# A change to a kernel

A Trainium2 kernel in raw Bass. Each change is traced through the code before it is run; then its result is given, and at the end why.

## The inputs

From the reference program:

~~~python
kernel_name = 'mk_gnn_preln_d4_gnn_r32_636da7'
~~~

The reference program's inputs, by name, type and shape:

~~~text
x: float32 [3125, 32]
src: int32 [100000]
dst: int32 [100000]
edge_attr_3: float32 [100000, 3]
edge_attr_32: float32 [100000, 32]
edge_weight: float32 [100000]
L0_gnn_u: float32 [1, 8]
L0_gnn_W1: float32 [128, 64]
L0_gnn_b1: float32 [128]
L0_gnn_gamma: float32 [128]
L0_gnn_beta: float32 [128]
L0_gnn_W2: float32 [32, 128]
L0_gnn_b2: float32 [32]
L1_gnn_w1: float32 [1, 64]
L1_gnn_b1: float32 [64]
L1_gnn_w2: float32 [64, 384]
L1_gnn_b2: float32 [384]
L3_gnn_gammas: float32 [3, 32]
L3_gnn_betas: float32 [3, 32]
~~~

## The kernel

This version passes the check below. Parts that the changes do not touch are left out, as marked.

~~~python
from contextlib import ExitStack
from math import sqrt
import concourse.bass as bass
from concourse import mybir
ALU = mybir.AluOpType
ACT = mybir.ActivationFunctionType
F32 = mybir.dt.float32
BF16 = mybir.dt.bfloat16
I32 = mybir.dt.int32
AX = mybir.AxisListType.X
P = 128
NODES, EDGES, FEAT = 3125, 100000, 32
NA = -(-NODES // P)
NP = NA * P
LAST = NODES - (NA - 1) * P
CH = -(-EDGES // (16 * P)) * 16
STEPS = CH // 4
PAIRS = CH // 2
PARTS = (2, 4)
HI = [-(-NA // n) for n in PARTS]
A_LO = 13
KEPT = 9
RING = NA - KEPT
HID0, HID1 = 128, 64
MSG = 34
ROW = 96
ZERO_PIECES = 20
BEHIND = 3
FULL = 28
TOGETHER = STEPS - BEHIND + 4 * FULL
EARLY = TOGETHER + 3 * (STEPS // 4 - FULL)
NCOL = [(n, min(512, NP - n)) for n in range(0, NP, 512)]
EPS = 1e-5
ALPHA = 0.9
BIG = NP * NP
def ds(start, size):
    if isinstance(start, int):
        return slice(start, start + size)
    return bass.ds(start, size)
def gnn_program(nc, x_in, src_in, dst_in, srcT_in, dstT_in, ea3_in, ea32_in, ew_in, ewT_in,
                w1T_in, b1_in, gamma_in, beta_in, w2T_in, b2_in, l1w1_in, l1b1_in, l1w2_in, l1b2_in,
                gam3_in, bet3_in, out):
    with ExitStack() as ctx:
        def sb(name, shape, dt=F32):
            return ctx.enter_context(nc.sbuf_tensor(name, shape, dt))
        def sem(name):
            return ctx.enter_context(nc.semaphore(name))
        adj_w = nc.dram_tensor("adj_w", [BIG + 2 * P, 1], F32, kind="Internal").ap()
        adj_c = nc.dram_tensor("adj_c", [BIG + 2 * P, 1], F32, kind="Internal").ap()
        keys_dram = nc.dram_tensor("keys_dram", [CH, P], F32, kind="Internal").ap()
        feat_dram = nc.dram_tensor("feat_dram", [NP, ROW], F32, kind="Internal").ap()
# ... lines 52 to 56 left out
        spare = sb("spare", [P, 2])
        ones_bf = sb("ones_bf", [P, 1], BF16)
        ones_f = sb("ones_f", [P, P])
        zero_bf = sb("zero_bf", [P, 512], BF16)
        valid = sb("valid", [P, NA])
        kept = sb("kept", [P, KEPT, NP])
        kept_all = kept[:, :, :].rearrange("p k n -> p (k n)")
        placed = [0]
        def edge(*dims, dt=F32, parts=P):
            n = 1
            for d in dims:
                n *= d
            words = n // 2 if dt == BF16 else n
            lo = placed[0]
            placed[0] += words
            assert placed[0] <= KEPT * NP
            v = kept_all[0:parts, lo:lo + words]
            if dt != F32:
                v = v.bitcast(dt)
            if len(dims) == 1:
                return v
            names = ["d%d" % i for i in range(len(dims))]
            return v.rearrange("p (%s) -> p %s" % (" ".join(names), " ".join(names)), **dict(zip(names, dims)))
        src_i = edge(CH, dt=I32)
# ... lines 81 to 90 left out
        sc_idx = edge(CH)
        sc_val = edge(PAIRS, 2, 2)
        add_to = sb("add_to", [P, 2, 2], I32)
        add_val = sb("add_val", [P, 2, 2, 2])
        count_to = sb("count_to", [P, 2], I32)
        count_val = sb("count_val", [P, 2])
        late_idx = sb("late_idx", [P, 2 * (PAIRS - EARLY)])
        late_val = sb("late_val", [P, PAIRS - EARLY, 2])
        pause = sb("pause", [1, 4])
        take_from = sb("take_from", [P, 2, 4], I32)
# ... lines 101 to 109 left out
        gath = edge(2, 4, ROW)
# ... lines 111 to 130 left out
        zn = sb("zn", [P, NA, FEAT])
# ... lines 132 to 136 left out
        fsum = sb("fsum", [P, 6, FEAT])
        bnst = sb("bnst", [P, len(NCOL), 6])
        bnagg = sb("bnagg", [P, 6])
        zring = sb("zring", [P, 8, FEAT])
        big = sb("big", [P, 4, NP])
        zeros = big[:, 0, :]
# ... lines 143 to 155 left out
        prod_all = prod[:, :, :, :].rearrange("p q k n -> p (q k n)")
        srcT = prod_all[0:112, 0:7 * P].bitcast(I32)
# ... lines 158 to 160 left out
        aggT = prod_all[:, 0:NP]
        ps = ctx.enter_context(nc.psum_tensor("ps", [P, 8, 512], F32))
# ... lines 163 to 165 left out
        s_zeroed = sem("adj_zeroed")
# ... lines 167 to 175 left out
        s_gath = [sem(f"gath{q}") for q in range(2)]
# ... lines 177 to 181 left out
        s_idx = sem("scatter_rows_ready")
        s_addto = sem("add_rows_placed")
        s_addval = sem("add_values_placed")
        s_cntto = sem("count_rows_placed")
        s_cntval = sem("count_values_placed")
        s_late = sem("late_counts_kept")
        s_take = sem("gather_rows_placed")
        s_aw = sem("adj_w_added")
        s_ac = sem("adj_c_added")
# ... lines 191 to 200 left out
        s_terms = sem("terms_ready")
# ... lines 202 to 217 left out
        s_z = sem("z_ready")
        s_zr = sem("zring_ready")
        s_blk = [sem(f"adj_block{q}") for q in range(4)]
        s_kept = sem("kept_blocks")
        s_mm = sem("block_used")
        s_aggc = sem("agg_copied")
        s_agga = sem("agg_copied_act")
        s_turn = sem("agg_turned")
        s_fs = sem("feature_sums")
        s_fsp = sem("feature_sums_in_psum")
        s_fin = sem("result_ready")
        s_out = sem("out_stored")
        def steps(eng, body):
            for s in range(2):
                body(s, s, 0)
            with eng.Fori(1, STEPS // 2 - 1) as t:
                for q in range(2):
                    body(t * 2 + q, q, t)
            for s in range(STEPS - 2, STEPS):
                body(s, s % 2, s // 2)
        def first(s, n=2):
            return isinstance(s, int) and s < n
        def is_last(s, n=1):
            return isinstance(s, int) and s >= STEPS - n
        def part_sums(n, part, width, rows=None):
            per_bank = PARTS[n] // 2
            c0 = part % per_bank * HI[n] * width
            return ps[:, part // per_bank, c0:c0 + (HI[n] if rows is None else rows) * width]
        block = ctx.enter_context(nc.Block())
        @block.sync
        def _(sp):
# ... lines 249 to 266 left out
            def load_keys(d, q):
                if not first(d):
                    sp.wait_ge(s_gap, 2 * (d - 1))
                row = keys_dram[ds(2 * d, 2), :].rearrange("(o c) p -> o (c p)", o=1)
                sp.dma_start(keyrow[:, q, :], row.broadcast_to([P, 2 * P])).then_inc(s_krow[q], 16)
            def load0(s, q, t):
                load_keys(s, q)
                if not first(s):
                    sp.wait_ge(s_prod[0], 4 * (s - 1))
                sp.dma_start(attr[:, q, :, :].rearrange("p k f -> p (k f)"),
                             ea32_in[:, ds(s * (4 * FEAT), 4 * FEAT)]).then_inc(s_attr[q], 16)
            steps(sp, load0)
            sp.wait_ge(s_table, 1)
            sp.dma_start(feat_dram.rearrange("(a b) r -> b a r", b=P), table).then_inc(s_feat, 16)
            def load1(s, q, t):
                load_keys(s + STEPS, q)
                if not first(s):
                    sp.wait_ge(s_hid, s - 1)
                row = ewT_in[ds(4 * s, 4), :].rearrange("(o c) p -> o (c p)", o=1)
                sp.dma_start(wrow[:, q, :], row.broadcast_to([HID1, 4 * P])).then_inc(s_wrow[q], 16)
            steps(sp, load1)
            sp.wait_ge(s_aw, 32 * PAIRS)
            sp.wait_ge(s_ac, 32 * EARLY)
            sp.wait_ge(s_late, 1)
            sp.wait_ge(s_feat, 16)
            sp.wait_ge(s_sum[1], CH)
            def load_round(r, adj):
                for i in range(RING):
                    if i >= 12:
                        sp.wait_ge(s_mm, r * NA + (i + KEPT - 3))
                    elif i >= 4 or not first(r, 1):
                        sp.wait_ge(s_mm, r * NA + (i - 3))
                    m = i if i < RING // 2 else i + KEPT
                    sp.dma_start(big[:, i % 4, :], adj[m * P:(m + 1) * P, :]).then_inc(s_blk[i % 4], 16)
            for layer, sums in enumerate((adj_w, adj_c)):
                adj = sums[0:BIG, :].rearrange("(s d) o -> s (d o)", d=NP)
                if layer == 1:
                    sp.wait_ge(s_ac, 32 * PAIRS)
                    sp.wait_ge(s_mm, 2 * NA + RING // 2 + KEPT)
                for c in range(KEPT):
                    m = RING // 2 + c
                    sp.dma_start(kept[:, c, :], adj[m * P:(m + 1) * P, :]).then_inc(s_kept, 16)
                load_round(3 * layer, adj)
                with sp.Fori(3 * layer + 1, 3 * layer + 3) as r:
                    load_round(r, adj)
# ... lines 312 to 317 left out
        def _(pool):
            pool.memset(zeros, 0.0).then_inc(s_zero, 1)
            pool.memset(ident[:, :], 0.0).then_inc(s_const, 1)
            pool.memset(earlier[:, :], 1.0).then_inc(s_const, 1)
# ... lines 322 to 329 left out
            pool.iota(iota_b[:, :], [[1, PARTS[1] * P]], base=0, channel_multiplier=0,
                      allow_small_or_imprecise_dtypes=True).then_inc(s_const, 1)
            pool.iota(iota_a[:, :], [[1, HI[0]]], base=0, channel_multiplier=0,
                      allow_small_or_imprecise_dtypes=True).then_inc(s_const, 1)
            pool.iota(spare[:, :], [[P, 2]], base=BIG, channel_multiplier=1,
                      allow_small_or_imprecise_dtypes=True).then_inc(s_const, 1)
            last_entry = pool.to_reg(BIG + 2 * P - 1)
            last_node = pool.to_reg(NP - 1)
            def snap(v):
                return v if isinstance(v, int) else pool.snap(v)
            def hold_for_waits(n):
                pool.tensor_tensor(pause[:, n:n + 1], spare[0:1, 0:1], spare[0:1, 1:2], ALU.add)
            def add_pair(d, q, kinds=(0, 1)):
                ready, landed = snap(d + 1), snap(d * 32)
                idx, val = sc_idx[:, ds(2 * d, 2)], sc_val[:, ds(d, 1), :, :].rearrange("p d v j -> p (d v) j")
                pool.wait_ge(s_idx, ready)
                pool.tensor_copy(add_to[:, q, :], idx).then_inc(s_addto, 1)
                pool.tensor_copy(add_val[:, q, :, :], val).then_inc(s_addval, 1)
                pool.wait_ge(s_addto, ready)
                pool.wait_ge(s_addval, ready)
                for v in kinds:
                    adj, done = ((adj_c, s_ac), (adj_w, s_aw))[v]
                    if not first(d, 1):
                        pool.wait_ge(done, landed)
                    hold_for_waits(v)
                    for j in range(2):
                        pool.indirect_dma_start(adj, bass.IndirectOffsetOnAxis(ap=add_to[:, q, j:j + 1], axis=0),
                                                add_val[:, q, v, j:j + 1], None, bounds_check=last_entry,
                                                compute_op=ALU.add).then_inc(done, 16)
            def add_counts(d, idx, val):
                n = d - TOGETHER
                placed, landed = snap(n + 1), snap(d * 32)
                pool.wait_ge(s_ac, landed)
                pool.tensor_copy(count_to[:, :], idx).then_inc(s_cntto, 1)
                pool.tensor_copy(count_val[:, :], val).then_inc(s_cntval, 1)
                pool.wait_ge(s_cntto, placed)
                pool.wait_ge(s_cntval, placed)
                hold_for_waits(3)
                for j in range(2):
                    pool.indirect_dma_start(adj_c, bass.IndirectOffsetOnAxis(ap=count_to[:, j:j + 1], axis=0),
                                            count_val[:, j:j + 1], None, bounds_check=last_entry,
                                            compute_op=ALU.add).then_inc(s_ac, 16)
            pool.wait_ge(s_zeroed, 16 * (2 * ZERO_PIECES + 2))
            add_pair(0, 0)
            with pool.Fori(0, (STEPS - BEHIND - 1) // 2) as t:
                add_pair(t * 2 + 1, 1)
                add_pair(t * 2 + 2, 0)
            pool.wait_ge(s_feat, 16)
            def gather(s, q):
                taken = snap(s + 1)
                if not first(s):
                    pool.wait_ge(s_terms, snap(2 * (s - 1)))
                pool.tensor_copy(take_from[:, q, :], src_i[:, ds(4 * s, 4)]).then_inc(s_take, 1)
                pool.wait_ge(s_take, taken)
                hold_for_waits(2)
                for k in range(4):
                    pool.indirect_dma_start(gath[:, q, k, :], None, feat_dram,
                                            bass.IndirectOffsetOnAxis(ap=take_from[:, q, k:k + 1], axis=0),
                                            bounds_check=last_node).then_inc(s_gath[q], 16)
            gather(0, 0)
            def four_steps(t, counts):
                for k in range(4):
                    s, q = t * 4 + k, k % 2
                    if not is_last(s):
                        gather(s + 1, 1 - q)
                    add_pair(s + (STEPS - BEHIND), 1 - q, (0, 1) if counts == 4 else (1,))
                    if k < counts < 4:
                        c = t * 3 + (STEPS - BEHIND + FULL + k)
                        add_counts(c, sc_idx[:, ds(2 * c, 2)],
                                   sc_val[:, ds(c, 1), 0, :].rearrange("p d j -> p (d j)"))
            four_steps(0, 4)
            with pool.Fori(1, FULL) as t:
                four_steps(t, 4)
            with pool.Fori(FULL, STEPS // 4 - 1) as t:
                four_steps(t, 3)
            four_steps(STEPS // 4 - 1, 3)
            for d in range(PAIRS - BEHIND, PAIRS):
                add_pair(d, d % 2, (1,))
            pool.wait_ge(s_late, 1)
            with pool.Fori(0, PAIRS - EARLY) as i:
                add_counts(i + EARLY, late_idx[:, ds(2 * i, 2)], late_val[:, ds(i, 1), :].rearrange("p d j -> p (d j)"))
        @block.scalar
        def _(act):
            act.wait_ge(s_zero, 1)
            act.wait_ge(s_keysd, 16)
            for adj in (adj_w, adj_c):
                act.dma_start(adj[BIG:BIG + 2 * P, :].rearrange("(p c) o -> p (c o)", p=P),
                              zeros[:, 0:2]).then_inc(s_zeroed, 16)
            def zero_piece(t, adj):
                act.dma_start(adj[ds(t * (BIG // ZERO_PIECES), BIG // ZERO_PIECES), :]
                              .rearrange("(p i c) o -> p i (c o)", p=P, i=2),
                              zeros[:, 0:BIG // ZERO_PIECES // P // 2].unsqueeze(1)
                              .broadcast_to([P, 2, BIG // ZERO_PIECES // P // 2])).then_inc(s_zeroed, 16)
            for t in range(2):
                for adj in (adj_w, adj_c):
                    zero_piece(t, adj)
            ln = [0]
            def std():
                ln[0] += 1
                act.wait_ge(s_var, ln[0])
                act.activation(st[:, 3, :], st[:, 2, :], ACT.Sqrt).then_inc(s_std, 1)
# ... lines 431 to 434 left out
            def compare(d, q):
                act.wait_ge(s_krow[q], d * 8 - q * 8 + 16)
                if not first(d, 1):
                    act.wait_ge(s_same, d)
                for i in range(2):
                    act.activation(key_gap[:, i, :], keyrow[:, q, :], ACT.Square, scale=-1.0,
                                   bias=key[:, ds(2 * d + i, 1)]).then_inc(s_gap, 1)
                act.wait_ge(s_gap, 2 * d + 2)
                if not first(d):
                    act.wait_ge(s_ded, d - 1)
                act.activation(same[:, q, :, :], key_gap[:, :, :], ACT.Relu, scale=-1.0,
                               bias=1.0).then_inc(s_same, 1)
            def onehots(n, s, q, bcol):
                wide = PARTS[n] * P
                if not first(s, 1):
                    act.wait_ge(s_oh[n], s)
                for k in range(4):
                    act.activation(dist2[:, k, 0:wide], iota_b[:, 0:wide], ACT.Square, scale=-1.0,
                                   bias=bcol[:, ds(4 * s + k, 1)]).then_inc(s_dist[n], 1)
                act.wait_ge(s_dist[n], 4 * (s + 1))
                if not first(s):
                    act.wait_ge(s_sum[n], 4 * (s - 1))
                act.activation(onehot[:, q, :, 0:wide], dist2[:, :, 0:wide], ACT.Relu, scale=-1.0,
                               bias=1.0).then_inc(s_oh[n], 1)
            act.wait_ge(s_edge, 1)
            def phase0(s, q, t):
                compare(s, q)
                onehots(0, s, q, b_src)
            for q in range(2):
                phase0(q, q, 0)
            with act.Fori(1, ZERO_PIECES - 1) as t:
                for q, adj in enumerate((adj_w, adj_c)):
                    zero_piece(t + 1, adj)
# ... lines 468 to 479 left out
            def phase1(s, q, t):
                compare(s + STEPS, q)
                act.wait_ge(s_wrow[q], 16 * (t + 1))
                if not first(s):
                    act.wait_ge(s_rad, 2 * (s - 1))
                act.activation(hidT[0:HID1, q, :], wrow[:, q, :], ACT.Relu, scale=l1w1[:, 0:1],
                               bias=l1b1[:, 0:1]).then_inc(s_hid, 1)
                if not first(s):
                    act.wait_ge(s_prod[1], 4 * (s - 1))
                act.activation(res[:, q, :, 40:41], wt[:, ds(4 * s, 4)].unsqueeze(2), ACT.Copy).then_inc(s_wcol, 1)
                onehots(1, s, q, b_dst)
            steps(act, phase1)
# ... lines 492 to 495 left out
            for r in range(6):
                act.wait_ge(s_z, r + 1)
                def copy_z(i, half):
                    if not first(i, 1):
                        act.wait_ge(s_mm, NA * r + 8 * i + 4 * half - 4)
                    act.activation(zring[:, 4 * half:4 * half + 4, :], zn[:, ds(8 * i + 4 * half, 4), :],
                                   ACT.Copy).then_inc(s_zr, 1)
                copy_z(0, 0)
                copy_z(0, 1)
                with act.Fori(1, NA // 8) as i:
                    copy_z(i, 0)
                    copy_z(i, 1)
                act.wait_ge(s_mm, NA * r + 20)
                act.activation(zring[:, 0:1, :], zn[:, NA - 1:NA, :], ACT.Copy).then_inc(s_zr, 1)
                act.wait_ge(s_mm, NA * (r + 1))
                for n in (1, 3, 5, 6):
                    c0, w = NCOL[n]
                    act.activation(aggT[:, c0:c0 + w], ps[:, n, 0:w], ACT.Copy).then_inc(s_agga, 1)
                if r == 2:
                    std()
                if r >= 3:
                    act.wait_ge(s_var, 4 + r)
                    act.activation(fsum[:, 3, :], fsum[:, 2, :], ACT.Sqrt).then_inc(s_std, 1)
        @block.tensor
        def _(pe):
            def open_banks(banks):
                for n in banks:
                    mm = pe.matmul(ps[:, n, :], zero_bf[:, 0:P], zero_bf[:, :], start=True, stop=True,
                                   skip_group_check=True)
                return mm
# ... lines 526 to 539 left out
            def scatter(n, s, q, k, width):
                pe.wait_ge(s_oh[n], s + 1)
                pe.wait_ge(s_prod[n], 4 * s + k + 1)
                for part in range(PARTS[n]):
                    mm = pe.matmul(part_sums(n, part, width), onehot[:, q, k, part * P:(part + 1) * P],
                                   prod[:, q, k, 0:HI[n] * width], start=False, stop=False, skip_group_check=True)
                mm.then_inc(s_sum[n], 1)
# ... lines 547 to 549 left out
            def phase0(s, q, t):
                merge(s, q)
                for k in range(4):
                    scatter(0, s, q, k, FEAT)
# ... lines 554 to 574 left out
            def radial(s, q, g):
                pe.wait_ge(s_hid, s + 1)
                if not first(s, 1):
                    pe.wait_ge(s_terms, 2 * s - 1 + g)
                for k in (2 * g, 2 * g + 1):
                    mm = pe.matmul(ps[:, 4 + k, 0:384], hidT[:, q, k * P:(k + 1) * P], w2mix[:, :],
                                   start=True, stop=True)
                mm.then_inc(s_rad, 1)
# ... lines 583 to 585 left out
            def phase1(s, q, t):
                merge(s + STEPS, q)
                if not is_last(s):
                    for g in range(2):
                        radial(s + 1, 1 - q, g)
                for k in range(4):
                    scatter(1, s, q, k, MSG)
            steps(pe, phase1)
            def spmm_round(r, norm):
                pe.wait_ge(s_z, r + 1)
                def block_times_z(m, values):
                    pe.wait_ge(s_zr, r * 7 + (m // 4 + 1))
                    g = 32 * (m % 4)
                    for n, (c0, w) in enumerate(NCOL):
                        mm = pe.matmul(ps[g:g + 32, n, 0:w], zring[:, m % 8, :], values[:, c0:c0 + w],
                                       start=(m < 4), stop=(m >= NA - 4), skip_group_check=True)
                    mm.then_inc(s_mm, 1)
                def ring_block(i):
                    m = i if i < RING // 2 else i + KEPT
                    pe.wait_ge(s_blk[i % 4], r * (RING // 4 * 16) + (i // 4 + 1) * 16)
                    block_times_z(m, big[:, i % 4, :])
                for i in range(RING // 2):
                    ring_block(i)
                pe.wait_ge(s_kept, 16 * KEPT * (2 if norm else 1))
                for c in range(KEPT):
                    block_times_z(RING // 2 + c, kept[:, c, :])
                for i in range(RING // 2, RING):
                    ring_block(i)
                for a in range(NA):
                    if a in (0, 8, 16):
                        pe.wait_ge(s_aggc, r * 3 + (a // 8 + 1))
                    if a in (4, 12, 20, 24):
                        pe.wait_ge(s_agga, r * 4 + {4: 1, 12: 2, 20: 3, 24: 4}[a])
                    bank, col = (7, a) if a < 16 else (0, a - 16)
                    mm = pe.matmul(ps[:, bank, col * FEAT:(col + 1) * FEAT], aggT[:, a * P:(a + 1) * P],
                                   stack_id[:, :], start=True, stop=True)
                mm.then_inc(s_turn, 1)
                if norm:
                    for i in range(2):
                        pe.wait_ge(s_fs, r * 2 - 6 + i + 1)
                        pe.matmul(ps[:, 1, i * FEAT:(i + 1) * FEAT], ones_f[:, :], fsum[:, 0, :],
                                  start=True, stop=True).then_inc(s_fsp, 1)
            with pe.Fori(0, 3) as r:
# ... lines 629 to 632 left out
        def _(dve):
            chain = [0]
            def link(ins):
                chain[0] += 1
                ins.then_inc(s_dve, 1)
                dve.wait_ge(s_dve, chain[0])
            def over_f(t):
                return t.unsqueeze(2).broadcast_to([P, NA, FEAT])
            def over_a(t):
                return t.unsqueeze(1).broadcast_to([P, NA, FEAT])
            V = nc.vector
            jobs = [0]
            def std():
                jobs[0] += 1
                dve.wait_ge(s_std, jobs[0])
            def layernorm():
                link(V.tensor_reduce(st[:, 0, :], x[:, :, :], AX, ALU.add))
                link(V.tensor_scalar(st[:, 1, :], st[:, 0, :], 1.0 / FEAT, None, ALU.mult))
                link(V.tensor_tensor(cen[:, :, :], x[:, :, :], over_f(st[:, 1, :]), ALU.subtract))
                link(V.tensor_tensor(sq[:, :, :], cen[:, :, :], cen[:, :, :], ALU.mult))
                link(V.tensor_reduce(st[:, 0, :], sq[:, :, :], AX, ALU.add))
                V.tensor_scalar(st[:, 2, :], st[:, 0, :], 1.0 / FEAT, EPS, ALU.mult, ALU.add).then_inc(s_var, 1)
                std()
                link(V.reciprocal(st[:, 1, :], st[:, 3, :]))
                link(V.tensor_tensor(sq[:, :, :], cen[:, :, :], over_f(st[:, 1, :]), ALU.mult))
                link(V.tensor_scalar(h[:, :, :], sq[:, :, :], 0.0, None, ALU.max))
# ... lines 659 to 702 left out
            def mark_earlier(d, q):
                dve.wait_ge(s_same, d + 1)
                if not first(d):
                    dve.wait_ge(s_ded, d - 1)
                within = same[:, q, :, :].rearrange("p i (j e) -> p (i j) e", j=2)[:, 0:4:3, :]
                V.tensor_tensor(same_tri[:, q, :, :], within, earlier[:, :].unsqueeze(1).broadcast_to([P, 2, P]),
                                ALU.mult).then_inc(s_tri, 1)
            def entries(d, q):
                dve.wait_ge(s_ded, d + 1)
                if not first(d, 1):
                    dve.wait_ge(s_idx, d)
                m = ps[:, 2 + q, 0:14].rearrange("p (j v) -> p j v", j=2)
                V.tensor_reduce(sc_val[:, ds(d, 1), :, :].rearrange("p d v j -> p (d j) v"),
                                m[:, :, 1:7].rearrange("p j (v i) -> p j v i", i=3), AX, ALU.add)
                V.scalar_tensor_tensor(out=offs[:, :], in0=m[:, :, 0], scalar=0.0, in1=to_spare[:, ds(2 * d, 2)],
                                       op0=ALU.is_gt, op1=ALU.mult).then_inc(s_offs, 1)
            def entry_places(d):
                dve.wait_ge(s_offs, d + 1)
                V.tensor_tensor(sc_idx[:, ds(2 * d, 2)], offs[:, :], key[:, ds(2 * d, 2)],
                                ALU.add).then_inc(s_idx, 1)
            def products(n, s, q, k, acol, rows, width):
                if not first(s):
                    dve.wait_ge(s_sum[n], 4 * s - 8 + k + 1)
                V.scalar_tensor_tensor(
                    out=prod[:, q, k, 0:HI[n] * width].rearrange("p (a m) -> p a m", a=HI[n]),
                    in0=iota_a[:, 0:HI[n]].unsqueeze(2).broadcast_to([P, HI[n], width]),
                    scalar=acol[:, ds(4 * s + k, 1)], in1=rows.unsqueeze(1).broadcast_to([P, HI[n], width]),
                    op0=ALU.is_equal, op1=ALU.mult).then_inc(s_prod[n], 1)
            def phase0(s, q, t):
                mark_earlier(s, q)
                dve.wait_ge(s_attr[q], 16 * (t + 1))
                for k in range(4):
                    products(0, s, q, k, a_src, attr[:, q, k, :], FEAT)
                    if k == 2:
                        entries(s, q)
                entry_places(s)
# ... lines 739 to 765 left out
            Q = w2mix[:, 0:256].rearrange("h (o x) -> h o x", o=16)
            AB = w2mix[:, 256:384].rearrange("h (u x) -> h u x", u=8)
# ... lines 768 to 781 left out
            dve.wait_ge(s_zeroed, 16 * (2 * ZERO_PIECES + 2))
# ... lines 783 to 787 left out
            def phase1(s, q, t):
                dve.wait_ge(s_gath[q], 64 * (t + 1))
                F = gath[:, q, :, :].rearrange("p k (t c) -> p k t c", c=16)
                r3 = rdir[:, ds(4 * s, 4), :]
# ... lines 792 to 803 left out
                for g in range(2):
                    dve.wait_ge(s_rad, 2 * s + g + 1)
                    T = terms[:, g, :, :]
# ... lines 807 to 836 left out
            dve.wait_ge(s_idx, PAIRS)
            V.tensor_copy(late_idx[:, :], sc_idx[:, 2 * EARLY:2 * PAIRS])
            V.tensor_copy(late_val[:, :, :], sc_val[:, EARLY:PAIRS, 0, :]).then_inc(s_late, 1)
# ... lines 840 to 848 left out
            V.tensor_scalar(dinv[:, 0, :], deg[:, :, 0], 1.2e-35, None, ALU.max)
            V.tensor_scalar(dinv[:, 1, :], deg[:, :, 1], 1.0, None, ALU.add).then_inc(s_var, 1)
            std()
            link(V.reciprocal(dinv[:, :, :], dinv[:, :, :]))
# ... lines 853 to 855 left out
            turned = ((0, 16, 7), (16, NA, 0))
            def part(a0, a1, bank):
                return ps[:, bank, 0:(a1 - a0) * FEAT].rearrange("p (a f) -> p a f", f=FEAT)
            def copy_sums(r):
                dve.wait_ge(s_mm, NA * (r + 1))
                for n in (0, 2, 4):
                    V.tensor_copy(aggT[:, n * 512:(n + 1) * 512], ps[:, n, :]).then_inc(s_aggc, 1)
                dve.wait_ge(s_turn, r + 1)
            V.tensor_tensor(zn[:, :, :], h[:, :, :], over_f(dinv[:, 0, :]), ALU.mult).then_inc(s_z, 1)
            link(V.tensor_scalar(cen[:, :, :], h[:, :, :], 1.0 - ALPHA, None, ALU.mult))
            for r in range(3):
# ... lines 867 to 874 left out
                if r < 2:
                    V.tensor_tensor(zn[:, :, :], h[:, :, :], over_f(dinv[:, 0, :]), ALU.mult).then_inc(s_z, 1)
            link(V.tensor_tensor(x[:, :, :], x[:, :, :], h[:, :, :], ALU.add))
            layernorm()
            V.tensor_tensor(zn[:, :, :], h[:, :, :], over_f(dinv[:, 1, :]), ALU.mult).then_inc(s_z, 1)
            def over_nodes(i, r, src):
                V.tensor_reduce(fsum[:, 0, :], src.rearrange("p a f -> p f a"), AX, ALU.add).then_inc(s_fs, 1)
                dve.wait_ge(s_fsp, 2 * (r - 3) + i + 1)
                return ps[:, 1, i * FEAT:(i + 1) * FEAT]
# ... lines 884 to 904 left out
_INS = [("x", (NP, FEAT)), ("src", (P, CH)), ("dst", (P, CH)), ("srcT", (112, 7 * P)), ("dstT", (112, 7 * P)),
# ... lines 906 to 909 left out
def kernel(**inputs):
# ... lines 911 to 914 left out
    def padded(a, rows, fill):
        return _np.concatenate([a, _np.full((rows - a.shape[0],) + a.shape[1:], fill, a.dtype)])
# ... lines 917 to 931 left out
    for name, shape in _INS:
        a = _np.ascontiguousarray(data[name].reshape(shape))
        arrays[f"in_{name}"] = a
        args.append(nc.dram_tensor(f"in_{name}", shape, mybir.dt.from_np(a.dtype), kind="ExternalInput").ap())
    args.append(nc.dram_tensor("out_0", (NODES, FEAT), F32, kind="ExternalOutput").ap())
# ... lines 937 to 940 left out
~~~

## The check

Each version is built for the chip and then run in the instruction-level simulator with its race detector on. The run must end, and the outputs must be finite and agree with the reference within bounds. A version can fail by a data race, a semaphore race, a deadlock, NaN or inf, wrong values, a read of memory that it has not written, or a refusal by the build. The simulator fills memory that was never written with NaN and refuses most reads of bytes that still belong to an earlier tile. The race detector takes semaphore waits and drains, with what follows from them, as order. Queue order serves between TensorE's matmuls and transposes, except in the row-tile case below; on another engine it does not order a compute instruction's write after an earlier compute instruction's read, whatever the distance. It also counts as data races, when nothing orders them, two engines on one PSUM bank and 32-partition quadrant, reads included; two matmuls from different row tiles of one tiling mode into one bank and quadrant; and two Pool instructions in which different Q7 cores both read or both write the same 16 partitions, the cores being counted from each operand's start partition. A wait on an engine's compute instruction covers its earlier compute instructions. Most reads of SBUF or PSUM bytes last written under another tensor's name are refused, padding included.

## Change 1, to the kernel above

~~~diff
--- before.py
+++ after.py
@@ -25,10 +25,10 @@
 MSG = 34
 ROW = 96
 ZERO_PIECES = 20
+HALF = NP // 2
+FIRST = 150
 BEHIND = 3
-FULL = 28
-TOGETHER = STEPS - BEHIND + 4 * FULL
-EARLY = TOGETHER + 3 * (STEPS // 4 - FULL)
+ORDER0 = [*range(RING // 2), *range(RING // 2 + KEPT, NA), *range(RING // 2, RING // 2 + KEPT)]
 NCOL = [(n, min(512, NP - n)) for n in range(0, NP, 512)]
 EPS = 1e-5
 ALPHA = 0.9
@@ -45,8 +45,9 @@
             return ctx.enter_context(nc.sbuf_tensor(name, shape, dt))
         def sem(name):
             return ctx.enter_context(nc.semaphore(name))
-        adj_w = nc.dram_tensor("adj_w", [BIG + 2 * P, 1], F32, kind="Internal").ap()
-        adj_c = nc.dram_tensor("adj_c", [BIG + 2 * P, 1], F32, kind="Internal").ap()
+        both = nc.dram_tensor("both", [BIG + 2 * P, 2], F32, kind="Internal").ap()
+        adj_w = nc.dram_tensor("adj_w", [NP, NP], F32, kind="Internal").ap()
+        adj_c = nc.dram_tensor("adj_c", [NP, NP], F32, kind="Internal").ap()
         keys_dram = nc.dram_tensor("keys_dram", [CH, P], F32, kind="Internal").ap()
         feat_dram = nc.dram_tensor("feat_dram", [NP, ROW], F32, kind="Internal").ap()
         ident = sb("ident", [P, P])
@@ -88,16 +89,8 @@
         wt = edge(CH)
         wparts = edge(CH, 7, dt=BF16)
         rdir = edge(CH, 5)
-        sc_idx = edge(CH)
+        sc_idx = edge(CH, dt=I32)
         sc_val = edge(PAIRS, 2, 2)
-        add_to = sb("add_to", [P, 2, 2], I32)
-        add_val = sb("add_val", [P, 2, 2, 2])
-        count_to = sb("count_to", [P, 2], I32)
-        count_val = sb("count_val", [P, 2])
-        late_idx = sb("late_idx", [P, 2 * (PAIRS - EARLY)])
-        late_val = sb("late_val", [P, PAIRS - EARLY, 2])
-        pause = sb("pause", [1, 4])
-        take_from = sb("take_from", [P, 2, 4], I32)
         keyrow = edge(2, 2 * P)
         key_gap = edge(2, 2 * P)
         same = edge(2, 2, 2 * P, dt=BF16)
@@ -154,6 +147,8 @@
         tmp_i = big[:, 3, 0:CH].bitcast(I32)
         wrest = big[:, 3, CH:2 * CH]
         prod_all = prod[:, :, :, :].rearrange("p q k n -> p (q k n)")
+        stage_c = prod_all[:, 0:2 * HALF].rearrange("p (t n) -> p t n", t=2)
+        stage_w = kept[:, KEPT - 1, :].rearrange("p (t n) -> p t n", t=2)
         srcT = prod_all[0:112, 0:7 * P].bitcast(I32)
         dstT = prod_all[0:112, 7 * P:14 * P].bitcast(I32)
         keyT = prod_all[0:112, 14 * P:21 * P]
@@ -180,14 +175,7 @@
         s_ded = sem("merged_ready")
         s_offs = sem("offs_ready")
         s_idx = sem("scatter_rows_ready")
-        s_addto = sem("add_rows_placed")
-        s_addval = sem("add_values_placed")
-        s_cntto = sem("count_rows_placed")
-        s_cntval = sem("count_values_placed")
-        s_late = sem("late_counts_kept")
-        s_take = sem("gather_rows_placed")
-        s_aw = sem("adj_w_added")
-        s_ac = sem("adj_c_added")
+        s_add = sem("entries_added")
         s_dist = [sem(f"p{n}_dist_ready") for n in range(2)]
         s_oh = [sem(f"p{n}_onehot_ready") for n in range(2)]
         s_prod = [sem(f"p{n}_prod_ready") for n in range(2)]
@@ -220,6 +208,12 @@
         s_blk = [sem(f"adj_block{q}") for q in range(4)]
         s_kept = sem("kept_blocks")
         s_mm = sem("block_used")
+        s_half = sem("first_half_used")
+        s_ld = [sem(f"half{q}_loaded") for q in range(4)]
+        s_wcp = sem("w_half_copied")
+        s_ccp = sem("c_half_copied")
+        s_wout = [sem(f"w_half{q}_stored") for q in range(2)]
+        s_cout = [sem(f"c_half{q}_stored") for q in range(2)]
         s_aggc = sem("agg_copied")
         s_agga = sem("agg_copied_act")
         s_turn = sem("agg_turned")
@@ -285,30 +279,43 @@
                 row = ewT_in[ds(4 * s, 4), :].rearrange("(o c) p -> o (c p)", o=1)
                 sp.dma_start(wrow[:, q, :], row.broadcast_to([HID1, 4 * P])).then_inc(s_wrow[q], 16)
             steps(sp, load1)
-            sp.wait_ge(s_aw, 32 * PAIRS)
-            sp.wait_ge(s_ac, 32 * EARLY)
-            sp.wait_ge(s_late, 1)
+            sp.wait_ge(s_add, 32 * PAIRS)
             sp.wait_ge(s_feat, 16)
             sp.wait_ge(s_sum[1], CH)
+            pairs_of = both[0:BIG, :].rearrange("(s d) o -> s (d o)", d=NP)
+            for j in range(2 * NA):
+                i, half = j // 2, j % 2
+                m = ORDER0[i]
+                if j >= 4:
+                    sp.wait_ge(s_mm if half else s_half, i - 1)
+                    sp.wait_ge(s_wcp, j - 3)
+                    sp.wait_ge(s_ccp, j - 3)
+                sp.dma_start(big[:, j % 4, :],
+                             pairs_of[m * P:(m + 1) * P, half * NP:(half + 1) * NP]).then_inc(s_ld[j % 4], 16)
+            sp.wait_ge(s_half, NA)
+            sp.wait_ge(s_mm, NA)
+            sp.wait_ge(s_wcp, 2 * NA)
+            sp.wait_ge(s_ccp, 2 * NA)
+            for t in range(2):
+                sp.wait_ge(s_wout[t], 16 * RING)
             def load_round(r, adj):
                 for i in range(RING):
                     if i >= 12:
                         sp.wait_ge(s_mm, r * NA + (i + KEPT - 3))
-                    elif i >= 4 or not first(r, 1):
+                    elif i >= 4 or not first(r):
                         sp.wait_ge(s_mm, r * NA + (i - 3))
                     m = i if i < RING // 2 else i + KEPT
                     sp.dma_start(big[:, i % 4, :], adj[m * P:(m + 1) * P, :]).then_inc(s_blk[i % 4], 16)
-            for layer, sums in enumerate((adj_w, adj_c)):
-                adj = sums[0:BIG, :].rearrange("(s d) o -> s (d o)", d=NP)
-                if layer == 1:
-                    sp.wait_ge(s_ac, 32 * PAIRS)
-                    sp.wait_ge(s_mm, 2 * NA + RING // 2 + KEPT)
-                for c in range(KEPT):
-                    m = RING // 2 + c
-                    sp.dma_start(kept[:, c, :], adj[m * P:(m + 1) * P, :]).then_inc(s_kept, 16)
-                load_round(3 * layer, adj)
-                with sp.Fori(3 * layer + 1, 3 * layer + 3) as r:
-                    load_round(r, adj)
+            load_round(1, adj_w)
+            load_round(2, adj_w)
+            for t in range(2):
+                sp.wait_ge(s_cout[t], 16 * NA)
+            sp.wait_ge(s_mm, 2 * NA + RING // 2 + KEPT)
+            for c in range(KEPT):
+                m = RING // 2 + c
+                sp.dma_start(kept[:, c, :], adj_c[m * P:(m + 1) * P, :]).then_inc(s_kept, 16)
+            with sp.Fori(3, 6) as r:
+                load_round(r, adj_c)
             sp.wait_ge(s_fin, 1)
             sp.dma_start(out[0:(NA - 1) * P, :].rearrange("(a b) f -> b a f", b=P),
                          x[:, 0:NA - 1, :]).then_inc(s_out, 16)
@@ -335,94 +342,52 @@
                       allow_small_or_imprecise_dtypes=True).then_inc(s_const, 1)
             last_entry = pool.to_reg(BIG + 2 * P - 1)
             last_node = pool.to_reg(NP - 1)
-            def snap(v):
-                return v if isinstance(v, int) else pool.snap(v)
-            def hold_for_waits(n):
-                pool.tensor_tensor(pause[:, n:n + 1], spare[0:1, 0:1], spare[0:1, 1:2], ALU.add)
-            def add_pair(d, q, kinds=(0, 1)):
-                ready, landed = snap(d + 1), snap(d * 32)
-                idx, val = sc_idx[:, ds(2 * d, 2)], sc_val[:, ds(d, 1), :, :].rearrange("p d v j -> p (d v) j")
-                pool.wait_ge(s_idx, ready)
-                pool.tensor_copy(add_to[:, q, :], idx).then_inc(s_addto, 1)
-                pool.tensor_copy(add_val[:, q, :, :], val).then_inc(s_addval, 1)
-                pool.wait_ge(s_addto, ready)
-                pool.wait_ge(s_addval, ready)
-                for v in kinds:
-                    adj, done = ((adj_c, s_ac), (adj_w, s_aw))[v]
-                    if not first(d, 1):
-                        pool.wait_ge(done, landed)
-                    hold_for_waits(v)
-                    for j in range(2):
-                        pool.indirect_dma_start(adj, bass.IndirectOffsetOnAxis(ap=add_to[:, q, j:j + 1], axis=0),
-                                                add_val[:, q, v, j:j + 1], None, bounds_check=last_entry,
-                                                compute_op=ALU.add).then_inc(done, 16)
-            def add_counts(d, idx, val):
-                n = d - TOGETHER
-                placed, landed = snap(n + 1), snap(d * 32)
-                pool.wait_ge(s_ac, landed)
-                pool.tensor_copy(count_to[:, :], idx).then_inc(s_cntto, 1)
-                pool.tensor_copy(count_val[:, :], val).then_inc(s_cntval, 1)
-                pool.wait_ge(s_cntto, placed)
-                pool.wait_ge(s_cntval, placed)
-                hold_for_waits(3)
+            def add_pair(d):
+                pool.wait_ge(s_idx, d + 1)
+                if d:
+                    pool.wait_ge(s_add, 32 * d)
                 for j in range(2):
-                    pool.indirect_dma_start(adj_c, bass.IndirectOffsetOnAxis(ap=count_to[:, j:j + 1], axis=0),
-                                            count_val[:, j:j + 1], None, bounds_check=last_entry,
-                                            compute_op=ALU.add).then_inc(s_ac, 16)
-            pool.wait_ge(s_zeroed, 16 * (2 * ZERO_PIECES + 2))
-            add_pair(0, 0)
-            with pool.Fori(0, (STEPS - BEHIND - 1) // 2) as t:
-                add_pair(t * 2 + 1, 1)
-                add_pair(t * 2 + 2, 0)
+                    pool.indirect_dma_start(both,
+                                            bass.IndirectOffsetOnAxis(ap=sc_idx[:, 2 * d + j:2 * d + j + 1], axis=0),
+                                            sc_val[:, d, j, :], None, bounds_check=last_entry,
+                                            compute_op=ALU.add).then_inc(s_add, 16)
+            def gather(s, ks):
+                if s >= 2:
+                    pool.wait_ge(s_terms, 2 * (s - 1))
+                for k in ks:
+                    pool.indirect_dma_start(gath[:, s % 2, k, :], None, feat_dram,
+                                            bass.IndirectOffsetOnAxis(ap=src_i[:, 4 * s + k:4 * s + k + 1], axis=0),
+                                            bounds_check=last_node).then_inc(s_gath[s % 2], 16)
+            pool.wait_ge(s_zeroed, 16 * (2 * ZERO_PIECES + 1))
+            for d in range(FIRST):
+                add_pair(d)
             pool.wait_ge(s_feat, 16)
-            def gather(s, q):
-                taken = snap(s + 1)
-                if not first(s):
-                    pool.wait_ge(s_terms, snap(2 * (s - 1)))
-                pool.tensor_copy(take_from[:, q, :], src_i[:, ds(4 * s, 4)]).then_inc(s_take, 1)
-                pool.wait_ge(s_take, taken)
-                hold_for_waits(2)
-                for k in range(4):
-                    pool.indirect_dma_start(gath[:, q, k, :], None, feat_dram,
-                                            bass.IndirectOffsetOnAxis(ap=take_from[:, q, k:k + 1], axis=0),
-                                            bounds_check=last_node).then_inc(s_gath[q], 16)
-            gather(0, 0)
-            def four_steps(t, counts):
-                for k in range(4):
-                    s, q = t * 4 + k, k % 2
-                    if not is_last(s):
-                        gather(s + 1, 1 - q)
-                    add_pair(s + (STEPS - BEHIND), 1 - q, (0, 1) if counts == 4 else (1,))
-                    if k < counts < 4:
-                        c = t * 3 + (STEPS - BEHIND + FULL + k)
-                        add_counts(c, sc_idx[:, ds(2 * c, 2)],
-                                   sc_val[:, ds(c, 1), 0, :].rearrange("p d j -> p (d j)"))
-            four_steps(0, 4)
-            with pool.Fori(1, FULL) as t:
-                four_steps(t, 4)
-            with pool.Fori(FULL, STEPS // 4 - 1) as t:
-                four_steps(t, 3)
-            four_steps(STEPS // 4 - 1, 3)
-            for d in range(PAIRS - BEHIND, PAIRS):
-                add_pair(d, d % 2, (1,))
-            pool.wait_ge(s_late, 1)
-            with pool.Fori(0, PAIRS - EARLY) as i:
-                add_counts(i + EARLY, late_idx[:, ds(2 * i, 2)], late_val[:, ds(i, 1), :].rearrange("p d j -> p (d j)"))
+            gather(0, range(4))
+            added = FIRST
+            for s in range(STEPS):
+                for g in range(2):
+                    if s + 1 < STEPS:
+                        gather(s + 1, (2 * g, 2 * g + 1))
+                    if added < min(PAIRS, s + STEPS + 1 - BEHIND):
+                        add_pair(added)
+                        added += 1
+            for d in range(added, PAIRS):
+                add_pair(d)
         @block.scalar
         def _(act):
             act.wait_ge(s_zero, 1)
             act.wait_ge(s_keysd, 16)
-            for adj in (adj_w, adj_c):
-                act.dma_start(adj[BIG:BIG + 2 * P, :].rearrange("(p c) o -> p (c o)", p=P),
-                              zeros[:, 0:2]).then_inc(s_zeroed, 16)
-            def zero_piece(t, adj):
-                act.dma_start(adj[ds(t * (BIG // ZERO_PIECES), BIG // ZERO_PIECES), :]
+            act.dma_start(both[BIG:BIG + 2 * P, :].rearrange("(p c) o -> p (c o)", p=P),
+                          zeros[:, 0:4]).then_inc(s_zeroed, 16)
+            def zero_piece(t, half):
+                lo = half * (BIG // 2)
+                act.dma_start(both[ds(t * (BIG // ZERO_PIECES // 2) + lo, BIG // ZERO_PIECES // 2), :]
                               .rearrange("(p i c) o -> p i (c o)", p=P, i=2),
                               zeros[:, 0:BIG // ZERO_PIECES // P // 2].unsqueeze(1)
                               .broadcast_to([P, 2, BIG // ZERO_PIECES // P // 2])).then_inc(s_zeroed, 16)
             for t in range(2):
-                for adj in (adj_w, adj_c):
-                    zero_piece(t, adj)
+                for half in range(2):
+                    zero_piece(t, half)
             ln = [0]
             def std():
                 ln[0] += 1
@@ -463,8 +428,8 @@
             for q in range(2):
                 phase0(q, q, 0)
             with act.Fori(1, ZERO_PIECES - 1) as t:
-                for q, adj in enumerate((adj_w, adj_c)):
-                    zero_piece(t + 1, adj)
+                for q in range(2):
+                    zero_piece(t + 1, q)
                     phase0(t * 2 + q, q, t)
             with act.Fori(ZERO_PIECES - 1, STEPS // 2) as t:
                 for q in range(2):
@@ -493,7 +458,49 @@
             ln[0] += 1
             act.wait_ge(s_var, ln[0])
             act.activation(dinv[:, :, :], dinv[:, :, :], ACT.Sqrt).then_inc(s_std, 1)
-            for r in range(6):
+            def group_z(g):
+                act.activation(zring[:, 4 * (g % 2):4 * (g % 2) + 4, :], zn[:, ORDER0[4 * g]:ORDER0[4 * g] + 4, :],
+                               ACT.Copy).then_inc(s_zr, 1)
+            act.wait_ge(s_z, 1)
+            group_z(0)
+            group_z(1)
+            for j in range(2 * NA):
+                i, half, t = j // 2, j % 2, j % 2
+                m = ORDER0[i]
+                act.wait_ge(s_ld[j % 4], 16 * (j // 4 + 1))
+                if i < RING and j >= 2:
+                    act.wait_ge(s_wout[t], 16 * (j // 2))
+                w_to = stage_w[:, t, :] if i < RING else kept[:, i - RING, half * HALF:(half + 1) * HALF]
+                if i == NA - 1:
+                    act.wait_ge(s_wout[t], 16 * RING)
+                act.activation(w_to, big[:, j % 4, :].rearrange("p (n o) -> p n o", o=2)[:, :, 1],
+                               ACT.Copy).then_inc(s_wcp, 1)
+                if i < RING:
+                    act.wait_ge(s_wcp, j + 1)
+                    act.dma_start(adj_w[m * P:(m + 1) * P, half * HALF:(half + 1) * HALF],
+                                  stage_w[:, t, :]).then_inc(s_wout[t], 16)
+                act.wait_ge(s_ccp, j + 1)
+                act.dma_start(adj_c[m * P:(m + 1) * P, half * HALF:(half + 1) * HALF],
+                              stage_c[:, t, :]).then_inc(s_cout[t], 16)
+                if half and i % 4 == 3:
+                    act.wait_ge(s_half, i + 1)
+                    act.wait_ge(s_mm, i + 1)
+                    if i < 15:
+                        group_z(i // 4 + 2)
+                    elif i == 15:
+                        act.activation(zring[:, 0:1, :], zn[:, ORDER0[NA - 1]:ORDER0[NA - 1] + 1, :],
+                                       ACT.Copy).then_inc(s_zr, 1)
+            def copy_sums(r):
+                act.wait_ge(s_mm, NA * (r + 1))
+                if r == 0:
+                    act.wait_ge(s_half, NA)
+                for n in (1, 3, 5, 6):
+                    c0, w = NCOL[n]
+                    act.activation(aggT[:, c0:c0 + w], ps[:, n, 0:w], ACT.Copy).then_inc(s_agga, 1)
+            for t in range(2):
+                act.wait_ge(s_cout[t], 16 * NA)
+            copy_sums(0)
+            for r in range(1, 6):
                 act.wait_ge(s_z, r + 1)
                 def copy_z(i, half):
                     if not first(i, 1):
@@ -507,10 +514,7 @@
                     copy_z(i, 1)
                 act.wait_ge(s_mm, NA * r + 20)
                 act.activation(zring[:, 0:1, :], zn[:, NA - 1:NA, :], ACT.Copy).then_inc(s_zr, 1)
-                act.wait_ge(s_mm, NA * (r + 1))
-                for n in (1, 3, 5, 6):
-                    c0, w = NCOL[n]
-                    act.activation(aggT[:, c0:c0 + w], ps[:, n, 0:w], ACT.Copy).then_inc(s_agga, 1)
+                copy_sums(r)
                 if r == 2:
                     std()
                 if r >= 3:
@@ -602,15 +606,25 @@
                     mm.then_inc(s_mm, 1)
                 def ring_block(i):
                     m = i if i < RING // 2 else i + KEPT
-                    pe.wait_ge(s_blk[i % 4], r * (RING // 4 * 16) + (i // 4 + 1) * 16)
+                    pe.wait_ge(s_blk[i % 4], (r - 1) * (RING // 4 * 16) + (i // 4 + 1) * 16)
                     block_times_z(m, big[:, i % 4, :])
                 for i in range(RING // 2):
                     ring_block(i)
-                pe.wait_ge(s_kept, 16 * KEPT * (2 if norm else 1))
+                if norm:
+                    pe.wait_ge(s_kept, 16 * KEPT)
+                else:
+                    pe.wait_ge(s_wcp, 2 * NA)
                 for c in range(KEPT):
                     block_times_z(RING // 2 + c, kept[:, c, :])
                 for i in range(RING // 2, RING):
                     ring_block(i)
+                turn(r)
+                if norm:
+                    for i in range(2):
+                        pe.wait_ge(s_fs, r * 2 - 6 + i + 1)
+                        pe.matmul(ps[:, 1, i * FEAT:(i + 1) * FEAT], ones_f[:, :], fsum[:, 0, :],
+                                  start=True, stop=True).then_inc(s_fsp, 1)
+            def turn(r):
                 for a in range(NA):
                     if a in (0, 8, 16):
                         pe.wait_ge(s_aggc, r * 3 + (a // 8 + 1))
@@ -620,12 +634,22 @@
                     mm = pe.matmul(ps[:, bank, col * FEAT:(col + 1) * FEAT], aggT[:, a * P:(a + 1) * P],
                                    stack_id[:, :], start=True, stop=True)
                 mm.then_inc(s_turn, 1)
-                if norm:
-                    for i in range(2):
-                        pe.wait_ge(s_fs, r * 2 - 6 + i + 1)
-                        pe.matmul(ps[:, 1, i * FEAT:(i + 1) * FEAT], ones_f[:, :], fsum[:, 0, :],
-                                  start=True, stop=True).then_inc(s_fsp, 1)
-            with pe.Fori(0, 3) as r:
+            pieces = ([(0, 512, 0, 0), (512, 512, 1, 0), (1024, 512, 2, 0), (1536, 64, 3, 0)],
+                      [(0, 448, 3, 64), (448, 512, 4, 0), (960, 512, 5, 0), (1472, 128, 6, 0)])
+            pe.wait_ge(s_z, 1)
+            for j in range(2 * NA):
+                i, half = j // 2, j % 2
+                pe.wait_ge(s_zr, i // 4 + 1)
+                pe.wait_ge(s_ld[j % 4], 16 * (j // 4 + 1))
+                g = 32 * (i % 4)
+                values = big[:, j % 4, :].rearrange("p (n o) -> p n o", o=2)
+                for c0, w, bank, col in pieces[half]:
+                    mm = pe.matmul(ps[g:g + 32, bank, col:col + w], zring[:, i % 8, :], values[:, c0:c0 + w, 1],
+                                   start=(i < 4 and (bank != 3 or not half)), stop=(i >= NA - 4),
+                                   skip_group_check=True)
+                mm.then_inc(s_mm if half else s_half, 1)
+            turn(0)
+            with pe.Fori(1, 3) as r:
                 spmm_round(r, False)
             with pe.Fori(3, 6) as r:
                 spmm_round(r, True)
@@ -712,7 +736,7 @@
                 if not first(d, 1):
                     dve.wait_ge(s_idx, d)
                 m = ps[:, 2 + q, 0:14].rearrange("p (j v) -> p j v", j=2)
-                V.tensor_reduce(sc_val[:, ds(d, 1), :, :].rearrange("p d v j -> p (d j) v"),
+                V.tensor_reduce(sc_val[:, ds(d, 1), :, :].rearrange("p d j v -> p (d j) v"),
                                 m[:, :, 1:7].rearrange("p j (v i) -> p j v i", i=3), AX, ALU.add)
                 V.scalar_tensor_tensor(out=offs[:, :], in0=m[:, :, 0], scalar=0.0, in1=to_spare[:, ds(2 * d, 2)],
                                        op0=ALU.is_gt, op1=ALU.mult).then_inc(s_offs, 1)
@@ -779,7 +803,7 @@
                                       ps[:, bank, 0:(a1 - a0) * 32].rearrange("p (a f) -> p a f", f=32), ALU.add)
             link(ins)
             layernorm()
-            dve.wait_ge(s_zeroed, 16 * (2 * ZERO_PIECES + 2))
+            dve.wait_ge(s_zeroed, 16 * (2 * ZERO_PIECES + 1))
             rows = table.rearrange("p a (t c) -> p a t c", c=16)
             comps = h[:, :, 8:32].rearrange("p a (v i) -> p a i v", i=3)
             V.tensor_copy(rows[:, :, 0, 0:8], h[:, :, 0:8])
@@ -834,9 +858,6 @@
                 for k in range(4):
                     products(1, s, q, k, a_dst, res[:, q, k, 8:42], MSG)
             steps(dve, phase1)
-            dve.wait_ge(s_idx, PAIRS)
-            V.tensor_copy(late_idx[:, :], sc_idx[:, 2 * EARLY:2 * PAIRS])
-            V.tensor_copy(late_val[:, :, :], sc_val[:, EARLY:PAIRS, 0, :]).then_inc(s_late, 1)
             dve.wait_ge(s_sum[1], CH)
             for part in range(PARTS[1]):
                 rows = len(range(part, NA, PARTS[1]))
@@ -863,6 +884,16 @@
                 dve.wait_ge(s_turn, r + 1)
             V.tensor_tensor(zn[:, :, :], h[:, :, :], over_f(dinv[:, 0, :]), ALU.mult).then_inc(s_z, 1)
             link(V.tensor_scalar(cen[:, :, :], h[:, :, :], 1.0 - ALPHA, None, ALU.mult))
+            for j in range(2 * NA):
+                t = j % 2
+                dve.wait_ge(s_ld[j % 4], 16 * (j // 4 + 1))
+                if j >= 2:
+                    dve.wait_ge(s_cout[t], 16 * (j // 2))
+                V.tensor_copy(stage_c[:, t, :],
+                              big[:, j % 4, :].rearrange("p (n o) -> p n o", o=2)[:, :, 0]).then_inc(s_ccp, 1)
+            for t in range(2):
+                dve.wait_ge(s_cout[t], 16 * NA)
+            dve.wait_ge(s_half, NA)
             for r in range(3):
                 copy_sums(r)
                 for a0, a1, bank in turned:
~~~

### Trace

1. Hunks in order.
   - Constants: HALF 1600, FIRST 150 and ORDER0 appear; FULL, TOGETHER and EARLY go.
   - DRAM: `both` [BIG+256, 2] appears; `adj_w` and `adj_c` become [NP, NP].
   - SBUF: `sc_idx` becomes I32 and the pool staging buffers go. `stage_c` lies in `prod`, `stage_w` in `kept[:, 8]`.
   - Semaphores: `s_add` replaces `s_aw`/`s_ac`; `s_half`, `s_ld`, `s_wcp`, `s_ccp`, `s_wout` and `s_cout` are new.
   - SP: 50 half-block loads into `big`, then rounds 1 to 5.
   - Pool: unrolled pair adds and gathers.
   - Act: zeroing by halves, a first round that splits `both`, `group_z`, `copy_sums`.
   - PE: a round 0 in pieces, `turn` factored out, `s_blk` and `s_kept` counts shifted.
   - DVE: `sc_val` order (d, j, v), `s_zeroed` count, the `late_*` copies removed, the `stage_c` copies added.

2. Sizes: NA = 25, NP = 3200, RING = 16, KEPT = 9, CH = 784, STEPS = 196, PAIRS = 392. Is all of `both` zeroed? One piece is 256000 rows of 2, that is 128 × 2 × 2000 words. Twenty pieces per half cover 5120000 rows, which is BIG/2. The tail takes 4 words per partition. DMAs number 1 + 40, and both waits ask `16 * (2 * ZERO_PIECES + 1)` = 656. The counts agree.

3. Do pair adds keep index, value and order right? `sc_idx` is written by the DVE as int32, with sums below 2^24, so they are exact. Pool waits `s_idx >= d + 1`, and the reduce into `sc_val` is an earlier DVE instruction that this wait covers. Pair d waits `s_add >= 32 * d`, which is everything issued before it, so accumulates from different pairs never overlap; the skill's DMA page loses a write that lands inside another accumulate. Within a pair, j = 0 and j = 1 fly together as in the old code, relying on the merge, whose lines are left out. Column v = 0 is the count and v = 1 the weight; DVE copies 0 to `stage_c` and Act copies 1 to the weight side. This is consistent.

4. Can Pool block? The first 150 pairs need `s_idx` up to 150, inside phase 0's 196. At step s, `gather(s + 1)` waits `s_terms >= 2*s`, that is, step s-1. Pairs stop at index s + 193, behind the entries of steps already done. After s = 195, 389 pairs are in and three remain. The `phase1` lines are partly left out, but no printed line closes a cycle here.

5. Reuse of `kept`, `prod` and `big`: SP waits `s_add >= 12544`, `s_feat` and `s_sum[1] >= 784` before the first `s_ld` load, and Act and DVE write their stages only after `s_ld`. Scatter reads of `prod` end at `s_sum[1]`. `prod` must hold 2 × 4 × 416 = 3328 words per partition for phase 0's products, and `stage_c` uses 3200. No collision is visible.

6. The half-load ring, j = 0 to 49. Load j >= 4 waits for PE on the half four back, plus `s_wcp` and `s_ccp >= j - 3`. For j = 4: `s_half >= 1`, which is j = 0. For j = 7: `s_mm >= 2`, which is j = 3. `stage_w` at j = 2 waits `s_wout[0] >= 16`, and `stage_c` waits `s_cout[0] >= 16`. At i = 24, `kept[:, 8]` waits `s_wout[t] >= 256`. These close.

7. PSUM in round 0. Half 0 fills banks 0, 1, 2 and bank 3 columns 0 to 63; half 1 fills bank 3 columns 64 to 511, banks 4, 5, and 128 columns of bank 6. The total is 1600 + 1600. In half 1, bank 3 has start false. The Trainium skill's PSUM page says `first_mm` clears the whole bank over the written quadrants, so half 0's start leaves those bits clear and half 1 overwrites. Disjoint columns make this legal.

8. `zring` in round 0. PE reads `zring[:, i % 8, :]` after `pe.wait_ge(s_zr, i // 4 + 1)`. Act writes `group_z(0)` and `group_z(1)`, then at `half and i % 4 == 3`:
   - i = 3: group 2 into slots 0 to 3, `s_zr` = 3;
   - i = 7: group 3 into slots 4 to 7, `s_zr` = 4;
   - i = 11: group 4 into slots 0 to 3 for i = 16 to 19, `s_zr` = 5;
   - i = 15: `if i < 15` is false, so `elif i == 15` writes `zring[:, 0:1, :]` with `ORDER0[24]`, `s_zr` = 6;
   - i = 19 and 23: nothing.
   
   Six groups are needed, since i = 20 to 23 is group 5. `group_z(5)` is never called, and the single-row copy belongs after i = 19's block rather than i = 15's.

9. Is the i = 15 write ordered against the read of slot 0 at i = 16? Act waits `s_half >= 16` and `s_mm >= 16`, which cover PE reads through j = 31. PE's j = 32 reads slot 0 after `s_zr >= 5`, already supplied by group 4, and `s_ld[0] >= 144`. Load j = 32 waits `s_half >= 15`, `s_wcp >= 29` and `s_ccp >= 29`. None of these comes after Act's sixth `zring` write, and Act's write does not wait for j = 32. The matmuls j = 32 and 33 read the bytes that Act writes, with nothing between them in either direction. That is a data race on `zring` slot 0, whatever the timing.

10. What comes after? PE i = 20 waits `s_zr >= 6`, met by the misplaced write, and reads old group 3 rows from slots 4 to 7. At i = 24 PE waits `s_zr >= 7`, while only 6 increments exist before Act's `copy_sums(0)`, which itself waits `s_mm >= 25`. DVE waits `s_half >= 25` and SP likewise. All four would hang. Even with the race ignored, the run cannot end.

11. Remaining places. Rounds 1 to 5 load `s_blk` from `(r - 1)`, which matches five ring rounds. `s_kept` is 144 once, for the count matrix. `s_wcp >= 100... ` in step form is `2 * NA` = 50, met by Act's 50 copies. `load_round(1)` and `(2)` pass integers to `first(r)`, true only for r < 2; round 1's first four loads then rely on the SP waits `s_mm >= NA` and `s_half >= NA`. These close, though the run would not reach them.

12. Weighing: two certain faults share one cause, the threshold in `if i < 15`. The unordered write of `zring` slot 0 against the matmul of i = 16 is met eight blocks before the wait at i = 24 that nothing can satisfy. With the race detector on, the data race is expected to be reported first; a hang is the second candidate, should the detector report only on a finished run.

Verdict before the run: it fails with a data race (chance of passing: 2 in 100).

### Result

The version failed with a data race.

~~~text
RaceCondition: Single-core race (core 0)
WRITE(zring) without proper synchronization with prior op READ(zring) which is PE instruction #8037, but this WRITE is only synchronized with PE instructions through #8029.
Prior Instruction I-5310 :  PE Matmult out=[dt.float32@ps_set+3072:[[4096, 32], [1, 128]]] in=[dt.float32@big_set+6145:[[12800, 128], [2, 128]], dt.float32@zring_set:[[256, 128], [1, 32]]] start_tensor_calc=False stop_tensor_calc=False tile_size=(128, 32) tile_position=(0, 0)  update:S[block_used]++1
Current Instruction I-4151 : ACT Activation wait:S[block_used]>=16 out=[dt.float32@zring_set:[[256, 128], [1, 32]]] in=[dt.float32@zn_set+512:[[800, 128], [1, 32]], 0, 1, 0] func=ActivationFunctionType.Copy  update:S[zring_ready]++1
~~~

## Trying a fix

Steps 8 and 9 found it: the ACT write I-4151 to `zring` slot 0 waits only `block_used >= 16` (PE #8029), while PE #8037 reads that slot for i = 16. Raising both thresholds to 19 supplies `group_z(5)` and the late single-row copy.

~~~diff
--- before.py
+++ after.py
@@ -486,7 +486,7 @@
                     act.wait_ge(s_half, i + 1)
                     act.wait_ge(s_mm, i + 1)
-                    if i < 15:
+                    if i < 19:
                         group_z(i // 4 + 2)
-                    elif i == 15:
+                    elif i == 19:
                         act.activation(zring[:, 0:1, :], zn[:, ORDER0[NA - 1]:ORDER0[NA - 1] + 1, :],
                                        ACT.Copy).then_inc(s_zr, 1)
~~~

Group 5 now enters slots 4 to 7 after i = 15, and the last row enters slot 0 after `s_half` and `s_mm` reach 20, past every read of group 4. `s_zr` reaches 7, which i = 24 and the later `r * 7` offsets need. The waits close on paper. The remaining risk is a fault in the copied matrices or in rounds 1 to 5, which the first run never reached; passing is more likely. Chance of passing: 88 in 100.

The patched version passed the check.

The run confirms that the simulator, with its race detector on, finds no fault left in the patched version, rounds 1 to 5 included; it was not run on a chip. The patch cures the fault and gives up no part of the change. The cause says that the write "waits only `block_used >= 16`"; Act also waits `s_half` >= 16 just before, a count that likewise stops at i = 15.

## Why change 1 failed

The rule, from the check and its message, is that a write needs a wait after another engine's earlier read of the same bytes; the Trainium skill's architecture page calls unsynced access to the same memory a real hazard. Before the change, the single-row copy waited for `NA * r + 20`, past the last read of slots 0 to 3. On a chip (not run) the row could be overwritten early, and `s_zr` would never reach 7.

The trace in hindsight. The forecast was right. Step 9 decided it, with the threshold found in step 8. The message settles which of the two faults is reported first. The hang of step 10 was not run by itself; the patched version does not have it, since group 5 and the row at i = 19 bring the increments to seven.

Step 11's "`s_wcp >= 100... `" is false: the code asks `2 * NA` = 50, as that sentence goes on to say. Steps 3 and 4 rest partly on left-out lines, the merge and `phase1`, and say so; the patched version's pass bears them out for the simulator.

To carry over. When a loop refills a small ring and its last partial group has its own branch, list for every trip which group lands in which slot, check the waited count against that slot's last read, and total the increments against the largest wait.
